# Decayed gated attention with normalisation and a top-8 expert-bias gate

A Trainium2 kernel in raw Bass, and a series of changes to it. Each change is traced through the code, then its result is given.

The kernel layer-normalises the input rows, transposes them on TensorE into `xh` and `xl`, and walks 32 steps of head pair and batch block, two heads per step. For each head it projects, applies SiLU, forms `scores` in `psS`, multiplies them by the decay table `D`, runs `mix` into `psO`, gates the result and accumulates the output projection in `yacc`; most fp32 operands are split into a high and a low part. The router picks eight experts per row and stores its gate in `gscr`, which the final tiles multiply in. Each engine has a `Lane` whose queue is built in traced order and played in a `Block`, and DMAs count on `Port` semaphores. `wait_list` turns the events passed to each instruction into `wait_ge` calls and drops those already implied, while each `Ring` hands out a slot together with the events of its last readers.

## The inputs

The reference program's inputs, by name, type and shape:

~~~text
L0_attn_hidden_states: float32 [4, 512, 512]
L0_attn_slope_rate: float32 [16, 1, 1]
L0_attn_w_qkv: float32 [6144, 512]
L0_attn_w_gate: float32 [2048, 512]
L0_attn_w_out: float32 [512, 2048]
L0_attn_norm_w: float32 [2048]
L0_ffn_router_weight: float32 [64, 512]
L0_ffn_router_bias: float32 [64]
L0_ffn_expert_bias: float32 [64, 512]
~~~

## The kernel

This version passes the check below.

~~~python
from contextlib import ExitStack
import numpy as np
import concourse.bass as bass
from concourse import mybir
ALU = mybir.AluOpType
ACT = mybir.ActivationFunctionType
F32 = mybir.dt.float32
F32R = mybir.dt.float32r
AX = mybir.AxisListType.X
P = 128
B, N, H = 4, 512, 512
NH, HD = 16, 128
KT = H // P
PAIRS = NH // 2
E = 64
TOP = 8
NX = 6
TAKEN = -3e38
WARM = 3
LN_EPS = 1e-5
RMS_EPS = 1e-6
QK0, VV, QK1, GG, OO = range(5)
QK = (QK0, QK1)
CW = (512, 384, 256, 128)
CP = (0, 512, 896, 1152)
CS = (0, 512, 1024, 1280)
class Lane:
    def __init__(self, sem):
        self.sem, self.count, self.queue, self.known = sem, 0, [], {}
    def wait_list(self, after):
        need = {}
        for ev in after:
            lane, v, _ = ev
            if self.known.get(lane, 0) >= v:
                continue
            if any(o is not ev and o[2].get(lane, 0) >= v and (o[0], o[1]) != (lane, v) for o in after):
                continue
            need[lane] = max(need.get(lane, 0), v)
        for lane, v, known in after:
            for k, kv in known.items():
                if self.known.get(k, 0) < kv:
                    self.known[k] = kv
            if self.known.get(lane, 0) < v:
                self.known[lane] = v
        return [(lane.sem, v) for lane, v in need.items()]
    def do(self, make, *after, mark=True):
        self.queue.append((self.wait_list([a for a in after if a]), make, (self.sem, 1) if mark else None))
        if not mark:
            return None
        self.count += 1
        known = dict(self.known)
        known[self] = self.count
        return (self, self.count, known)
    def dma(self, port, out, in_, *after):
        def make(eng):
            return eng.dma_start(out, in_)
        self.queue.append((self.wait_list([a for a in after if a]), make, (port.sem, 16)))
        port.count += 16
        known = dict(self.known)
        known[port] = port.count
        return (port, port.count, known)
    def play(self, eng):
        for waits, make, inc in self.queue:
            for sem, v in waits:
                eng.wait_ge(sem, v)
            ins = make(eng)
            if inc:
                ins.then_inc(*inc)
class Port:
    def __init__(self, sem):
        self.sem, self.count = sem, 0
class Ring:
    def __init__(self, n):
        self.free = [(i, ()) for i in range(n)]
    def take(self):
        return self.free.pop(0)
    def give(self, i, *evs):
        self.free.append((i, evs))
def build(nc, x, w, slope, norm_w, rw, rb, eb, ident_in, steps_in, out):
    gscr = nc.dram_tensor("gscr", (B * N, H), F32, kind="Internal").ap()
    dscr = nc.dram_tensor("dscr", (NH, P + N), F32, kind="Internal").ap()
    dtab = nc.dram_tensor("dtab", (NH, P, N), F32, kind="Internal").ap()
    with ExitStack() as ctx:
        def sb(name, shape, dt=F32):
            return ctx.enter_context(nc.sbuf_tensor(name, shape, dt))
        def sem(name):
            return ctx.enter_context(nc.semaphore(name))
        xh, xl = sb("xh", [P, 3, KT, N], F32R), sb("xl", [P, 3, KT, N], F32R)
        wh, wl = sb("wh", [P, 5, 1024], F32R), sb("wl", [P, 5, 1024], F32R)
        vh, vl = sb("vh", [P, 6, 256], F32R), sb("vl", [P, 6, 256], F32R)
        qh, ql = sb("qh", [P, N], F32R), sb("ql", [P, N], F32R)
        kh, kl = sb("kh", [P, N], F32R), sb("kl", [P, N], F32R)
        ph, pl = sb("ph", [P, 1280], F32R), sb("pl", [P, 1280], F32R)
        zh, zl = sb("zh", [P, 2, N], F32R), sb("zl", [P, 2, N], F32R)
        rhl = sb("rhl", [P, KT, 2 * E], F32R)
        eh, el = sb("eh", [P, H], F32R), sb("el", [P, H], F32R)
        whl, wT = sb("whl", [P, 2 * E], F32R), sb("wT", [P, P], F32R)
        raw = sb("raw", [P, 2, 1024])
        T = sb("T", [P, 4, N])
        D = sb("D", [P, 2, 2, N])
        sg = sb("sg", [P, 2, N])
        yacc = sb("yacc", [P, 2, 4, H])
        ss = sb("ss", [P, 2, N])
        sq = sb("sq", [P, 2, N])
        xs = sb("xs", [P, NX, H])
        lg = sb("lg", [P, 4, E])
        ex = sb("ex", [P, 4, E])
        en = sb("en", [P, 4, E])
        rest = sb("rest", [P, E])
        wt = sb("wt", [P, E])
        ident = sb("ident", [P, P])
        ebase = sb("ebase", [P, E])
        mhalf = sb("mhalf", [P, 4])
        ones = sb("ones", [P, 1])
        dexp = sb("dexp", [P, E])
        dval = sb("dval", [P, E])
        dzero = sb("dzero", [NH, P])
        sl = sb("sl", [P, 1])
        nw = sb("nw", [P, NH])
        rbias = sb("rbias", [P, 1])
        st = sb("st", [P, 4, 6])
        mv = sb("mv", [P, 16, 2])
        ve = sb("ve", [P, 16])
        rstd = sb("rstd", [P, 16])
        mx = sb("mx", [P, 4])
        top = sb("top", [P, TOP])
        es = sb("es", [P, 4])
        s8 = sb("s8", [P, 1])
        ra = sb("ra", [P, 16, 2])
        vo = sb("vo", [P, 2, 4])
        ro = sb("ro", [P, 2, 4])
        psR = ctx.enter_context(nc.psum_tensor("psR", [P, 4, 512], F32))
        psS = ctx.enter_context(nc.psum_tensor("psS", [P, 1536], F32))
        psO = ctx.enter_context(nc.psum_tensor("psO", [P, 512], F32))
        pe, act, dve, pool = (Lane(sem(n)) for n in ("pe_done", "act_done", "dve_done", "pool_done"))
        sp = Lane(None)
        xs_port = [Port(sem(f"xs{i}")) for i in range(NX)]
        raw_port = [Port(sem(f"raw{i}")) for i in range(2)]
        d_port = [Port(sem(f"d{i}")) for i in range(2)]
        y_port = [[Port(sem(f"y{i}_{t}")) for t in range(4)] for i in range(2)]
        dscr_port = Port(sem("dscr_w"))
        def once(name, dst, src, *after):
            return sp.dma(Port(sem(name)), dst, src, *after)
        ring = Ring(4)
        tring = Ring(4)
        xring = Ring(NX)
        rring = Ring(2)
        sqring = Ring(2)
        def f32(ap):
            return ap.bitcast(F32)
        def mm(o, l, r, start, stop):
            return lambda e: e.matmul(o, l, r, start=start, stop=stop)
        def group(o, ops, after, then={}):
            for i, (l, r) in enumerate(ops):
                ev = pe.do(mm(o, l, r, i == 0, i == len(ops) - 1), *(after if i == 0 else ()), *then.get(i, ()),
                           mark=i == len(ops) - 1)
            return ev
        ln_ev = {}
        def load_x(tt):
            i, free = xring.take()
            return i, sp.dma(xs_port[i], xs[:, i, :], x[tt * P:(tt + 1) * P, :], *free)
        def moments(tt, i, ld):
            return dve.do(lambda v: v.bn_stats(st[:, tt % 4, :], xs[:, i, :]), ld)
        def spread(tt, e):
            e = dve.do(lambda v: v.bn_aggr(mv[:, tt, :], st[:, tt % 4, :]), e)
            e = dve.do(lambda v: v.tensor_scalar(ve[:, tt:tt + 1], mv[:, tt, 1:2], LN_EPS, None, ALU.add), e)
            ln_ev[tt] = pool.do(lambda g: g.tensor_tensor(rstd[:, tt:tt + 1], ve[:, tt:tt + 1], mhalf[:, 0:1],
                                                          ALU.pow), e, mhalf_ev)
        def stat(tt, i, ld):
            spread(tt, moments(tt, i, ld))
        def normalise(tt, i, ld):
            return dve.do(lambda v: v.tensor_scalar(xs[:, i, :], xs[:, i, :], mv[:, tt, 0:1], rstd[:, tt:tt + 1],
                                                    ALU.subtract, ALU.mult), ld, ln_ev[tt])
        x_ready, x_hi, x_used = {}, {}, {}
        def turn(i, nx, in_psO=False):
            bank, free = (None, o_free[0]) if in_psO else ring.take()
            dst = psO if in_psO else psR[:, bank, :]
            for k in range(KT):
                ev = pe.do(lambda e, k=k: e.transpose(dst[:, k * P:(k + 1) * P], xs[:, i, k * P:(k + 1) * P],
                                                      ident[:, :]), *((nx, ident_ev) + free if k == 0 else ()),
                           mark=k == KT - 1)
            xring.give(i, ev)
            return bank, ev
        def place(tt, bank, ev, slot, prev_use=None):
            t = tt % 4
            src = (psO[:, :] if bank is None else psR[:, bank, :]).rearrange("p (k t) -> p k t", k=KT)
            dh, dl = xh[:, slot, :, t * P:(t + 1) * P], xl[:, slot, :, t * P:(t + 1) * P]
            hi = act.do(lambda a: a.activation(dh, src, ACT.Copy), ev, prev_use)
            lo = dve.do(lambda v: v.tensor_sub(dl, src, f32(dh)), hi)
            if bank is None:
                o_free[0] = (lo,)
            else:
                ring.give(bank, lo)
            x_ready[slot] = x_ready[(slot, t)] = lo
            x_hi[(slot, t)] = hi
        def xpose(tt, i, nx, slot, prev_use=None):
            place(tt, *turn(i, nx), slot, prev_use)
        seq = list(range(PAIRS)) + list(range(PAIRS - 2, -1, -1))
        to_load = [(0, p) for p in (VV, QK0, GG, QK1, OO)]
        to_load += [(wi, p) for wi in range(1, len(seq)) for p in (VV, QK0, GG, QK1, OO)]
        w_ready, w_hi, w_used, loaded = {}, {}, {}, {}
        def load_piece():
            if to_load:
                wi, piece = to_load.pop(0)
                i, free = rring.take()
                loaded[(wi, piece)] = i, sp.dma(raw_port[i], raw[:, i, :], w[seq[wi], piece], *free)
        def split_half(wi, piece, c):
            i, ld = loaded[(wi, piece)]
            cs = slice(c * 512, c * 512 + 512)
            w_hi[(piece, c)] = hi = act.do(lambda e: e.activation(wh[:, piece, cs], raw[:, i, cs], ACT.Copy),
                                           ld, w_used.get(piece))
            w_ready[(piece, c)] = lo = dve.do(
                lambda e: e.tensor_sub(wl[:, piece, cs], raw[:, i, cs], f32(wh[:, piece, cs])), hi)
            if c == 1:
                rring.give(i, lo)
                load_piece()
        def split_piece(wi, piece):
            split_half(wi, piece, 0)
            split_half(wi, piece, 1)
        d_ready, d_used = {}, {}
        dtab_ev = {}
        def shift_decay(p0, p1):
            src = bass.AP(tensor=dscr.tensor, offset=2 * p0 * (P + N) + P,
                          ap=[[P + N, 2 * (p1 - p0)], [-1, P], [1, N]])
            ev = once(f"dtab{p0}", dtab[2 * p0:2 * p1], src, *dscr_ev)
            for p in range(p0, p1):
                dtab_ev[p] = ev
        def load_decay(wi):
            p = seq[wi]
            d_ready[wi] = sp.dma(d_port[wi % 2], D[:, wi % 2, :, :],
                                 dtab[2 * p:2 * p + 2].rearrange("h j t -> j h t"), d_used.get(wi - 2), dtab_ev[p])
        def project(slot, piece, off):
            bank, free = ring.take()
            ws = [slice(off + k * P, off + (k + 1) * P) for k in range(KT)]
            ops = [(wh[:, piece, ws[k]], xh[:, slot, k, :]) for k in range(KT)]
            ops += [(wh[:, piece, ws[k]], xl[:, slot, k, :]) for k in range(KT)]
            ops += [(wl[:, piece, ws[k]], xh[:, slot, k, :]) for k in range(KT)]
            ev = group(psR[:, bank, :], ops, (x_ready[slot], w_ready[(piece, off // 512)]) + free)
            w_used[piece] = x_used[slot] = ev
            return bank, ev
        owed = []
        def settle():
            while owed:
                owed.pop(0)()
        def silu(bank, ev, hi_ap, lo_ap, done):
            t, free = tring.take()
            e = act.do(lambda a: a.activation(T[:, t, :], psR[:, bank, :], ACT.Sigmoid), ev, *free)
            e = dve.do(lambda v: v.tensor_mul(T[:, t, :], psR[:, bank, :], T[:, t, :]), e)
            ring.give(bank, e)
            settle()
            def split():
                hi = act.do(lambda a: a.activation(hi_ap, T[:, t, :], ACT.Copy), e)
                ready[done] = lo = dve.do(lambda v: v.tensor_sub(lo_ap, T[:, t, :], f32(hi_ap)), hi)
                tring.give(t, lo)
            owed.append(split)
        ready = {}
        def vslot(s, t):
            return (s % 2) * 2 + t if t < 2 else 2 + t
        def values(s, t0, slot):
            bank, free = ring.take()
            for j in range(2):
                tk = slice((t0 + j) * P, (t0 + j + 1) * P)
                wv = [slice(k * 256, k * 256 + 256) for k in range(KT)]
                ops = [(xh[:, slot, k, tk], wh[:, VV, wv[k]]) for k in range(KT)]
                ops += [(xh[:, slot, k, tk], wl[:, VV, wv[k]]) for k in range(KT)]
                ops += [(xl[:, slot, k, tk], wh[:, VV, wv[k]]) for k in range(KT)]
                if s == 0 and t0 == j == 0:
                    then = {0: (x_hi[(slot, 0)], w_hi[(VV, 0)]), 2: (w_hi[(VV, 1)],),
                            4: (w_ready[(VV, 1)],), 8: (x_ready[(slot, 0)],)}
                else:
                    then = {0: (x_ready[(slot, t0 + j)], w_ready[(VV, 1)])}
                ev = group(psR[:, bank, j * 256:j * 256 + 256], ops, free if j == 0 else (), then)
            w_used[VV] = x_used[slot] = ev
            i = vslot(s, t0)
            silu(bank, ev, vh[:, i:i + 2, :].rearrange("p t n -> p (t n)"),
                 vl[:, i:i + 2, :].rearrange("p t n -> p (t n)"), ("v", s, t0 // 2))
        s_free = [None]
        def scores(qk_ready):
            evs = []
            for c in range(4):
                ks, o = slice(c * P, (c + 1) * P), psS[:, CS[c]:CS[c] + CW[c]]
                ops = [(kh[:, ks], qh[:, c * P:]), (kh[:, ks], ql[:, c * P:]), (kl[:, ks], qh[:, c * P:])]
                evs.append(group(o, ops, (qk_ready, s_free[0]) if c == 0 else ()))
            return [evs[0], evs[1], evs[3], evs[3]]
        def decayed(evs, wi, hh):
            done, pend = [None] * 4, None
            def finish(c, t, e):
                o = slice(CP[c], CP[c] + CW[c])
                e = act.do(lambda a: a.activation(ph[:, o], T[:, t, :CW[c]], ACT.Copy), e)
                e = dve.do(lambda v: v.tensor_sub(pl[:, o], T[:, t, :CW[c]], f32(ph[:, o])), e)
                tring.give(t, e)
                done[c] = e
            def decay(c, t, free):
                return dve.do(lambda v: v.tensor_mul(T[:, t, :CW[c]], psS[:, CS[c]:CS[c] + CW[c]],
                                                     D[:, wi % 2, hh, :CW[c]]), evs[c], d_ready[wi], *free)
            for c in range(4):
                t, free = tring.take()
                e = decay(c, t, free)
                settle()
                if pend:
                    finish(*pend)
                pend = (c, t, e)
            s_free[0] = d_used[wi] = e
            finish(*pend)
            return done
        o_free, sg_free, ss_ev = [()], {}, {}
        def mix(s, hh, p_ready):
            for c in range(4):
                i, hs = vslot(s, c), slice(hh * P, hh * P + P)
                o, ps = psO[:, c * P:], slice(CP[c], CP[c] + CW[c])
                ops = [(vh[:, i, hs], ph[:, ps]), (vl[:, i, hs], ph[:, ps]), (vh[:, i, hs], pl[:, ps])]
                for j, (l, r) in enumerate(ops):
                    ev = pe.do(mm(o, l, r, c == 0 and j == 0, c == 3 and j == 2),
                               *((p_ready[c], ready[("v", s, c // 2)]) if j == 0 else ()),
                               *(o_free[0] if c == 0 and j == 0 else ()), mark=c == 3 and j == 2)
            return ev
        def gated(u, s, hh, head, ev, sig, first):
            t, free = tring.take()
            z = dve.do(lambda v: v.scalar_tensor_tensor(T[:, t, :], psO[:, :], nw[:, head:head + 1],
                                                        sg[:, u % 2, :], ALU.mult, ALU.mult),
                       ev, sig, nw_ev, *free)
            sg_free[u] = z
            def split():
                hi = act.do(lambda a: a.activation(zh[:, hh, :], T[:, t, :], ACT.Copy), z)
                ready["z"] = lo = dve.do(lambda v: v.tensor_sub(zl[:, hh, :], T[:, t, :], f32(zh[:, hh, :])), hi)
                tring.give(t, lo)
            settle()
            if u == 2 * S - 1:
                split()
            else:
                owed.append(split)
            j, qfree = sqring.take()
            q = act.do(lambda a: a.activation(sq[:, j, :], psO[:, :], ACT.Square), z, *qfree)
            o_free[0] = (z, q)
            y = s % 2
            if first:
                a = pool.do(lambda g: g.tensor_copy(ss[:, y, :], sq[:, j, :]), q, ss_ev.get(y))
            else:
                a = pool.do(lambda g: g.tensor_add(ss[:, y, :], ss[:, y, :], sq[:, j, :]), q, ss_ev.get(y))
            ss_ev[y] = a
            sqring.give(j, a)
        def gate(u, slot, hh):
            bank, ev = project(slot, GG, hh * 512)
            e = act.do(lambda a: a.activation(sg[:, u % 2, :], psR[:, bank, :], ACT.Sigmoid), ev, sg_free.get(u - 2))
            ring.give(bank, e)
            return e
        y_ev = {}
        def rms(y):
            for t in range(4):
                ev = pe.do(mm(psO[:, t:t + 1], ss[:, y, t * P:(t + 1) * P], ones[:, :], True, True),
                           *((ss_ev[y], ones_ev) + o_free[0] if t == 0 else ()), mark=t == 3)
            ss_ev[y] = ev
            e = dve.do(lambda v: v.tensor_scalar(vo[:, y, :], psO[:, 0:4], 1.0 / (NH * HD), RMS_EPS,
                                                 ALU.mult, ALU.add), ev)
            o_free[0] = (e,)
            rms_ev[y] = pool.do(lambda g: g.tensor_tensor(ro[:, y, :], vo[:, y, :], mhalf[:, :], ALU.pow),
                                e, mhalf_ev)
        rms_ev, held = {}, {}
        def out_tile(bank, t, heads, after):
            tk = slice(t * P, (t + 1) * P)
            for hh in heads:
                wo = slice(hh * 512, hh * 512 + 512)
                ops = [(zh[:, hh, tk], wh[:, OO, wo]), (zh[:, hh, tk], wl[:, OO, wo]), (zl[:, hh, tk], wh[:, OO, wo])]
                for j, (l, r) in enumerate(ops):
                    ev = pe.do(mm(psR[:, bank, :], l, r, hh == 0 and j == 0, hh == 1 and j == 2),
                               *(after if hh == heads[0] and j == 0 else ()), mark=j == 2)
            w_used[OO] = ev
            return ev
        def add_tile(y, t, bank, ev, first):
            acc = yacc[:, y, t, :]
            if first:
                e = dve.do(lambda v: v.tensor_copy(acc, psR[:, bank, :]), ev, y_ev.get((y, t)))
            else:
                e = dve.do(lambda v: v.tensor_add(acc, psR[:, bank, :], acc), ev, y_ev.get((y, t)))
            ring.give(bank, e)
            y_ev[(y, t)] = e
        def project_out(y, first):
            for t in range(4):
                bank, free = ring.take()
                ev = out_tile(bank, t, (0, 1), (ready["z"], w_ready[(OO, 1)]) + free)
                add_tile(y, t, bank, ev, first)
        def fetch(tt, where=xs):
            rows = slice(tt * P, (tt + 1) * P)
            if where is D:
                i, used = len(seq) % 2, d_used[len(seq) - 2]
                sp.dma(d_port[i], D[:, i, 0, :], x[rows, :], used)
                ld = sp.dma(d_port[i], D[:, i, 1, :], gscr[rows, :], g_ev[tt], used)
                held[tt] = D[:, i, 0, :], D[:, i, 1, :], (ld,), lambda e: None
            elif where is raw:
                i, free = rring.take()
                ld = sp.dma(raw_port[i], raw[:, i, 0:512], x[rows, :], *free)
                ld = sp.dma(raw_port[i], raw[:, i, 512:1024], gscr[rows, :], g_ev[tt], *free)
                held[tt] = raw[:, i, 0:512], raw[:, i, 512:1024], (ld,), lambda e: rring.give(i, e)
            else:
                i, ldx = load_x(tt)
                j, free = xring.take()
                ldg = sp.dma(xs_port[j], xs[:, j, :], gscr[rows, :], g_ev[tt], *free)
                def give(e):
                    xring.give(i, e)
                    xring.give(j, e)
                held[tt] = xs[:, i, :], xs[:, j, :], (ldx, ldg), give
        def finish_tile(y, tt):
            t = tt % 4
            acc = yacc[:, y, t, :]
            xt, gt, landed, give = held.pop(tt)
            e = dve.do(lambda v: v.scalar_tensor_tensor(acc, acc, ro[:, y, t:t + 1], gt, ALU.mult, ALU.mult),
                       y_ev[(y, t)], rms_ev[y], *landed)
            e = dve.do(lambda v: v.tensor_add(acc, acc, xt), e)
            give(e)
            y_ev[(y, t)] = sp.dma(y_port[y][t], out[tt * P:(tt + 1) * P, :], acc, e)
        def scale_tile(y, tt, bank, ev):
            acc = yacc[:, y, tt % 4, :]
            xt, gt, landed, give = held[tt]
            e = dve.do(lambda v: v.tensor_mul(acc, psR[:, bank, :], gt), ev, *landed)
            ring.give(bank, e)
            y_ev[(y, tt % 4)] = e
        def finish_scaled_tile(y, tt):
            t = tt % 4
            acc = yacc[:, y, t, :]
            xt, gt, landed, give = held.pop(tt)
            e = dve.do(lambda v: v.scalar_tensor_tensor(acc, acc, ro[:, y, t:t + 1], xt, ALU.mult, ALU.add),
                       y_ev[(y, t)], rms_ev[y])
            y_ev[(y, t)] = sp.dma(y_port[y][t], out[tt * P:(tt + 1) * P, :], acc, e)
        lg_ev, ex_ev, g_ev, rt = {}, {}, {}, {}
        def router_logits(b, slot):
            bank, free = ring.take()
            ops = [(rhl[:, k, :], xh[:, slot, k, :]) for k in range(KT)]
            ops += [(rhl[:, k, :], xl[:, slot, k, :]) for k in range(KT)]
            ev = group(psR[:, bank, :], ops, (x_ready[slot], r_ready) + free)
            x_used[slot] = ev
            t, tfree = xring.take()
            e = act.do(lambda a: a.activation(xs[:, t, :], psR[:, bank, :], ACT.Identity, bias=rbias[:, :]),
                       ev, rbias_ev, *tfree)
            ring.give(bank, e)
            rt["logits"] = t, e
        def router_shift(b):
            t, e = rt["logits"]
            bank2, free = ring.take()
            for k in range(4):
                ev = pe.do(lambda p, k=k: p.transpose(psR[:, bank2, k * P:(k + 1) * P], xs[:, t, k * P:(k + 1) * P],
                                                      ident[:, :]), *((e,) + free if k == 0 else ()), mark=k == 3)
            xring.give(t, ev)
            src = psR[:, bank2, :].rearrange("p (t e) -> p t e", t=4)
            e = act.do(lambda a: a.activation(en[:, :, :], src[:, :, E:2 * E], ACT.Copy), ev, rt.get("en_free"))
            e = dve.do(lambda v: v.tensor_add(lg[:, :, :], src[:, :, 0:E], en[:, :, :]), e, rt.get("top_done"))
            ring.give(bank2, e)
            e = dve.do(lambda v: v.tensor_reduce(mx[:, :], lg[:, :, :], AX, ALU.max), e, rt.get("mx"))
            for k in range(4):
                e2 = dve.do(lambda v, k=k: v.tensor_scalar(lg[:, k, :], lg[:, k, :], mx[:, k:k + 1], None,
                                                           ALU.subtract), e)
            rt["mx"] = e2
            lg_ev[b] = e2
        def router_exp(b):
            prev = rt.get("top_done")
            e1 = act.do(lambda a: a.activation(ex[:, :, :], lg[:, :, :], ACT.Sigmoid), lg_ev[b], prev)
            e2 = act.do(lambda a: a.activation(en[:, :, :], lg[:, :, :], ACT.Sigmoid, scale=-1.0), lg_ev[b], prev)
            e = dve.do(lambda v: v.reciprocal(en[:, :, :], en[:, :, :]), e2)
            ex_ev[b] = rt["en_free"] = e = dve.do(lambda v: v.tensor_mul(ex[:, :, :], ex[:, :, :], en[:, :, :]), e, e1)
            e = dve.do(lambda v: v.tensor_reduce(es[:, :], ex[:, :, :], AX, ALU.add), e, prev)
            rt["sums"] = dve.do(lambda v: v.reciprocal(ra[:, 4 * b:4 * b + 4, 1], es[:, :]), e)
        def router_top(tt):
            b, k = divmod(tt, 4)
            prev = rt.get("top_done")
            e = dve.do(lambda v: v.max(top[:, :], lg[:, k, :]), ex_ev[b], prev)
            e = dve.do(lambda v: v.match_replace(rest[:, :], top[:, :], lg[:, k, :], TAKEN), e)
            wv = dve.do(lambda v: v.scalar_tensor_tensor(wt[:, :], rest[:, :], TAKEN / 2, ex[:, k, :],
                                                         ALU.is_lt, ALU.mult), e)
            hi = act.do(lambda a: a.activation(whl[:, 0:E], wt[:, :], ACT.Copy), wv, rt.get("whl_free"))
            e = dve.do(lambda v: v.tensor_reduce(s8[:, :], wt[:, :], AX, ALU.add), wv)
            e = dve.do(lambda v: v.tensor_mul(ra[:, tt, 0:1], s8[:, :], ra[:, tt, 1:2]), e, rt["sums"])
            lo = dve.do(lambda v: v.tensor_sub(whl[:, E:2 * E], wt[:, :], f32(whl[:, 0:E])), hi)
            rt["top_done"] = rt["whl"] = lo
        def router_turn(tt):
            bank, free = ring.take()
            ev = pe.do(lambda p: p.transpose(psR[:, bank, 0:P], f32(whl[:, :]), ident[:, :]), rt["whl"], *free)
            rt["whl_free"] = ev
            e = act.do(lambda a: a.activation(wT[:, :], psR[:, bank, 0:P], ACT.Copy), ev, rt.get("wT_free"))
            ring.give(bank, e)
            rt["wT"] = e
        def router_out(tt, i, ld):
            bank, free = ring.take()
            ev = group(psR[:, bank, :], [(wT[:, :], eh[:, :]), (wT[:, :], el[:, :])], (rt["wT"], e_ready) + free)
            rt["wT_free"] = ev
            nx = normalise(tt, i, ld)
            t, tfree = tring.take()
            e = dve.do(lambda v: v.tensor_scalar(T[:, t, :], xs[:, i, :], ra[:, tt, 0:1], None, ALU.mult), nx, *tfree)
            e = dve.do(lambda v: v.scalar_tensor_tensor(T[:, t, :], psR[:, bank, :], ra[:, tt, 1:2], T[:, t, :],
                                                        ALU.mult, ALU.add), e, ev)
            ring.give(bank, e)
            sg_e = act.do(lambda a: a.activation(xs[:, i, :], T[:, t, :], ACT.Sigmoid), e)
            e = dve.do(lambda v: v.tensor_mul(xs[:, i, :], xs[:, i, :], T[:, t, :]), sg_e)
            tring.give(t, e)
            g_ev[tt] = sp.dma(xs_port[i], gscr[tt * P:(tt + 1) * P, :], xs[:, i, :], e)
            xring.give(i, g_ev[tt])
        mhalf_ev = pool.do(lambda g: g.memset(mhalf[:, :], -0.5))
        ebase_ev = pool.do(lambda g: g.memset(ebase[:, :], float(np.e)))
        ones_ev = pool.do(lambda g: g.memset(ones[:, :], 1.0))
        rzero_ev = pool.do(lambda g: g.memset(rbias[:, :], 0.0))
        z_ev = pool.do(lambda g: g.memset(dzero[:, :], 0.0))
        act.do(lambda a: a.activation(es[:, 0:1], ones[:, :], ACT.Sigmoid), ones_ev)
        first_x = [load_x(t) for t in range(4)]
        ident_ev = once("ident_in", ident[:, :], ident_in)
        load_piece()
        sl_ev = once("slope_in", sl[:, :], bass.AP(tensor=slope.tensor, offset=0, ap=[[1, NH], [0, 8], [1, 1]]))
        dexp_ev = once("steps_in", dexp[:, :], steps_in)
        load_piece()
        nw_ev = once("nw_in", nw[:, :], norm_w)
        rbias_ev = once("rb_in", rbias[0:E, :], rb, rzero_ev)
        second_x = [load_x(4 + t) for t in range(2)]
        idle, _ = tring.take()
        e = dve.do(lambda v: v.memset(T[:, idle, :], 0.0))
        for i in range(WARM):
            ev = pe.do(mm(psS[:, 0:512], T[:, idle, 0:P], T[:, idle, :], True, True), e)
        tring.give(idle, ev)
        m = [moments(t, *first_x[t]) for t in range(2)]
        normal, turned = [], []
        for t in range(4):
            spread(t, m[t])
            if t < 2:
                m.append(moments(t + 2, *first_x[t + 2]))
            if t > 0:
                normal.append(normalise(t - 1, *first_x[t - 1]))
                turned.append(turn(first_x[t - 1][0], normal[t - 1]))
        normal.append(normalise(3, *first_x[3]))
        turned.append(turn(first_x[3][0], normal[3], True))
        split_half(0, VV, 0)
        second_x += [load_x(6 + t) for t in range(2)]
        split_half(0, VV, 1)
        place(0, *turned[0], 0)
        place(1, *turned[1], 0)
        place(2, *turned[2], 0)
        place(3, *turned[3], 0)
        split_piece(0, QK0)
        e = pool.do(lambda g: g.tensor_scalar(dexp[:, :], dexp[:, :], sl[:, :], None, ALU.mult), sl_ev, dexp_ev)
        dval_ev = pool.do(lambda g: g.tensor_tensor(dval[:, :], ebase[:, :], dexp[:, :], ALU.pow), e, ebase_ev)
        for t in range(2):
            stat(4 + t, *second_x[t])
        split_piece(0, GG)
        dscr_ev = (
            sp.dma(dscr_port, bass.AP(tensor=dscr.tensor, offset=0, ap=[[P + N, NH], [1, P]]), dzero[:, :], z_ev),
            sp.dma(dscr_port, bass.AP(tensor=dscr.tensor, offset=P, ap=[[P + N, NH], [E, 8], [1, E]]), dval[:, :],
                   dval_ev),
        )
        shift_decay(0, 1)
        load_decay(0)
        order = [(p, b) for p in range(PAIRS) for b in (0, 1)]
        order += [(p, b) for p in range(PAIRS - 1, -1, -1) for b in (2, 3)]
        S = len(order)
        wi_of = [s // 2 if s < 16 else (s - 2) // 2 for s in range(S)]
        xslot = {0: 0, 1: 1, 2: 2, 3: 0}
        pend = {}
        def later(u, fn):
            pend.setdefault(u, []).append(fn)
        def prep_tile(tt, u, slot):
            later(u - 2.5, lambda: held.__setitem__(tt, load_x(tt)))
            later(u - 2, lambda: stat(tt, *held[tt]))
            later(u - 1, lambda: held.__setitem__(tt, (held[tt][0], normalise(tt, *held[tt]))))
            later(u, lambda: xpose(tt, *held[tt], slot, x_used.get(slot)))
        def router(b, u):
            slot = xslot[b]
            later(u, lambda: router_logits(b, slot))
            later(u + 1, lambda: router_shift(b))
            later(u + 2, lambda: router_exp(b))
            for t in range(4):
                tt, v = b * 4 + t, u + 3 + 2 * t
                later(v, lambda tt=tt: router_top(tt))
                later(v + 0.5, lambda tt=tt: held.__setitem__(tt, load_x(tt)))
                later(v + 1.2, lambda tt=tt: router_turn(tt))
                later(v + 1, lambda tt=tt: router_out(tt, *held[tt]))
        router(0, 4)
        router(1, 14)
        for t in range(4):
            prep_tile(8 + t, 19 + 2 * t, 2)
            prep_tile(12 + t, (30, 30, 31, 32)[t], 0)
        def finish(u, tt, after, where=xs):
            later(u + 0.5, lambda: fetch(tt, where))
            if after:
                later(after, lambda: finish_tile(tt // 4 % 2, tt))
        for t in range(4):
            finish(30 + t // 2, t, 31 + t // 2)
            finish(32 + t // 2, 4 + t, 33 + t // 2)
            finish(61, 8 + t, (62.9, 62.9, 63, None)[t], raw if t == 3 else xs)
            finish((61, 61, 62.4, 62.4)[t], 12 + t, None, (raw, D, xs, xs)[t])
        router(2, 34)
        router(3, 44)
        def load_router():
            i, free = xring.take()
            held["r"] = i, sp.dma(xs_port[i], xs[:, i, 0:KT * E], rw, *free)
            j, free = xring.take()
            ld = sp.dma(xs_port[j], xs[0:E, j, :], eb, *free)
            held["e"] = j, sp.dma(xs_port[j], xs[E:P, j, :], eb, ld)
        def split_router():
            nonlocal r_ready, e_ready
            i, ld = held.pop("r")
            src = xs[:, i, 0:KT * E].rearrange("p (k e) -> p k e", k=KT)
            hi = act.do(lambda a: a.activation(rhl[:, :, 0:E], src, ACT.Copy), ld)
            r_ready = dve.do(lambda v: v.tensor_sub(rhl[:, :, E:2 * E], src, f32(rhl[:, :, 0:E])), hi)
            xring.give(i, r_ready)
            j, ld = held.pop("e")
            hi = act.do(lambda a: a.activation(eh[:, :], xs[:, j, :], ACT.Copy), ld)
            e_ready = dve.do(lambda v: v.tensor_sub(el[:, :], xs[:, j, :], f32(eh[:, :])), hi)
            xring.give(j, e_ready)
        r_ready = e_ready = None
        later(1.5, load_router)
        later(3, split_router)
        def hook(u):
            for fn in pend.pop(u, ()):
                fn()
        p_ready = None
        sig = {}
        def finish_head(u):
            s, hh = divmod(u, 2)
            p, b = order[s]
            ev = mix(s, hh, p_ready)
            gated(u, s, hh, 2 * p + hh, ev, sig[u], p == (0 if s < 16 else PAIRS - 1) and hh == 0)
        for s in range(S):
            p, b = order[s]
            slot, wi = xslot[b], wi_of[s]
            new_pair = s > 0 and wi_of[s - 1] != wi
            last_of_pair = s + 1 < S and wi_of[s + 1] != wi
            for hh in range(2):
                u = 2 * s + hh
                hook(u - 0.1)
                if u == 0:
                    values(0, 0, slot)
                    values(0, 2, slot)
                bank, ev = project(slot, QK[hh], 0)
                silu(bank, ev, kh[:, :], kl[:, :], "k")
                if u == 0:
                    stat(6, *second_x[2])
                bank, ev = project(slot, QK[hh], 512)
                silu(bank, ev, qh[:, :], ql[:, :], "q")
                if u == 1:
                    sig[u] = gate(u, slot, hh)
                    for t in range(2):
                        xpose(4 + t, second_x[t][0], normal[t], 1)
                if u > 0:
                    finish_head(u - 1)
                if u == 1:
                    for t in range(2, 4):
                        xpose(4 + t, second_x[t][0], normal[t], 1)
                if new_pair and hh == 0:
                    split_piece(wi, GG)
                if last_of_pair and hh == 1:
                    split_piece(wi + 1, QK0)
                hook(u + 0.2)
                if s == 0 and hh == 0:
                    settle()
                    sig[u] = gate(u, slot, hh)
                    stat(7, *second_x[3])
                    split_piece(0, QK1)
                elif hh == 0:
                    values(s, 2, slot)
                elif s + 1 < S:
                    values(s + 1, 0, xslot[order[s + 1][1]])
                if u == 2 * S - 1:
                    sig[u] = gate(u, slot, hh)
                    settle()
                evs = scores(ready["q"])
                if u == 0:
                    normal = [normalise(4 + t, *second_x[t]) for t in range(4)]
                p_ready = decayed(evs, wi, hh)
                if 1 < u < 2 * S - 1:
                    sig[u] = gate(u, slot, hh)
                if new_pair:
                    split_piece(wi, (QK1, OO)[hh])
                if s == 0 and hh == 1:
                    split_piece(0, OO)
                if s == 0 and hh == 0:
                    shift_decay(1, PAIRS)
                if s == 0 and hh == 0 or new_pair and hh == 1:
                    if wi + 1 < len(seq):
                        load_decay(wi + 1)
                if hh == 0 and s > 0:
                    first, last = (0, PAIRS - 1) if s - 1 < 16 else (PAIRS - 1, 0)
                    project_out((s - 1) % 2, order[s - 1][0] == first)
                    if order[s - 1][0] == last:
                        rms((s - 1) % 2)
                if last_of_pair and hh == 0:
                    split_piece(wi + 1, VV)
                hook(u)
                hook(u + 0.5)
        y, b = (S - 1) % 2, order[S - 1][1]
        settle()
        tiles = [ring.take() for t in range(4)]
        for t, (bank, free) in enumerate(tiles):
            out_tile(bank, t, (0,), (ready["z"], w_ready[(OO, 1)]) + free)
        finish_head(2 * S - 1)
        finish_tile((S - 2) % 2, order[S - 2][1] * 4 + 3)
        for t, (bank, _) in enumerate(tiles):
            pe.do(mm(psR[:, bank, :], ident[:, :], yacc[:, y, t, :], False, False), y_ev[(y, t)], mark=False)
        for t, (bank, _) in enumerate(tiles):
            ev = out_tile(bank, t, (1,), (ready["z"],))
            scale_tile(y, b * 4 + t, bank, ev)
            if t == 0:
                rms(y)
        for t in range(4):
            finish_scaled_tile(y, b * 4 + t)
        assert not pend
        ends = [y_ev[(y, t)] for y in range(2) for t in range(4)]
        with nc.Block() as block:
            @block.tensor
            def _(e):
                pe.play(e)
            @block.scalar
            def _(e):
                act.play(e)
            @block.vector
            def _(e):
                dve.play(e)
            @block.gpsimd
            def _(e):
                pool.play(e)
            @block.sync
            def _(e):
                sp.play(e)
                for port in xs_port + [dscr_port]:
                    e.wait_ge(port.sem, port.count)
                for lane, v, _ in ends:
                    e.wait_ge(lane.sem, v)
def kernel(L0_attn_hidden_states, L0_attn_slope_rate, L0_attn_w_qkv, L0_attn_w_gate, L0_attn_w_out, L0_attn_norm_w,
           L0_ffn_router_weight, L0_ffn_router_bias, L0_ffn_expert_bias):
    import concourse.bacc as _bacc
    from concourse.bass_utils import run_bass_kernel_spmd as _run
    def as_np(a):
        return np.ascontiguousarray(np.asarray(a))
    wq = as_np(L0_attn_w_qkv).reshape(PAIRS, 2, 3, HD, KT, P)
    wg = as_np(L0_attn_w_gate).reshape(PAIRS, 2, HD, KT, P)
    wo = as_np(L0_attn_w_out).reshape(H, PAIRS, 2, HD)
    w = np.empty((PAIRS, 5, P, 1024), wq.dtype)
    for i, piece in enumerate(QK):
        w[:, piece, :, 0:512] = wq[:, i, 1].transpose(0, 3, 2, 1).reshape(PAIRS, P, 512)
        w[:, piece, :, 512:1024] = wq[:, i, 0].transpose(0, 3, 2, 1).reshape(PAIRS, P, 512)
    w[:, VV] = wq[:, :, 2].transpose(0, 4, 3, 1, 2).reshape(PAIRS, P, 1024)
    w[:, GG] = wg.transpose(0, 4, 1, 3, 2).reshape(PAIRS, P, 1024)
    w[:, OO] = wo.transpose(1, 3, 2, 0).reshape(PAIRS, P, 1024)
    arrays = {
        "x": as_np(L0_attn_hidden_states).reshape(B * N, H),
        "w": w,
        "slope": as_np(L0_attn_slope_rate).reshape(NH, 1),
        "norm_w": np.ascontiguousarray(as_np(L0_attn_norm_w).reshape(NH, HD).T),
        "rw": np.ascontiguousarray(as_np(L0_ffn_router_weight).reshape(E, KT, P).transpose(2, 1, 0)).reshape(P, KT * E),
        "rb": as_np(L0_ffn_router_bias).reshape(E, 1),
        "eb": as_np(L0_ffn_expert_bias),
        "ident_in": np.eye(P, dtype=np.float32),
        "steps_in": -np.tile(np.arange(N, dtype=np.float32).reshape(8, E), (NH, 1)),
    }
    nc = _bacc.Bacc("TRN2", target_bir_lowering=False, num_devices=1)
    args = {n: nc.dram_tensor(n, a.shape, mybir.dt.from_np(a.dtype), kind="ExternalInput").ap()
            for n, a in arrays.items()}
    out = nc.dram_tensor("out_0_dram", (B * N, H), F32, kind="ExternalOutput").ap()
    build(nc, **args, out=out)
    r = _run(nc, [arrays], core_ids=[0])
    return r.results[0]["out_0_dram"].reshape(B, N, H)
~~~

## The check

Each version is built for the chip and then run in the instruction-level simulator with its race detector on. The run must end, and the outputs must be finite and agree with the reference within bounds. A version can fail by a data race (a PSUM bank conflict among them), a semaphore race, a deadlock, NaN or inf, wrong values, a read of memory that it has not written, or a refusal by the build. The simulator fills memory that was never written with NaN and refuses most reads of bytes that still belong to an earlier tile.

## Change 1, to the kernel above

~~~diff
--- before.py
+++ after.py
@@ -632,12 +632,10 @@
                 silu(bank, ev, qh[:, :], ql[:, :], "q")
                 if u == 1:
                     sig[u] = gate(u, slot, hh)
-                    for t in range(2):
-                        xpose(4 + t, second_x[t][0], normal[t], 1)
                 if u > 0:
                     finish_head(u - 1)
                 if u == 1:
-                    for t in range(2, 4):
+                    for t in range(4):
                         xpose(4 + t, second_x[t][0], normal[t], 1)
                 if new_pair and hh == 0:
                     split_piece(wi, GG)
~~~

The change moves the `xpose` calls for tiles 4 and 5 from before `finish_head(0)` to after it, so that all four tiles are transposed together. Two things are to be checked: whether slot 1 of `xh` and `xl` is filled before `values` and `project` first read it, and whether each `psR` bank that the moved calls take from `ring` carries its last reader's event.

`values(s + 1, 0, xslot[order[s + 1][1]])` at `u == 1` is the first reader of slot 1, and it is traced below the four `xpose` calls. Its two groups wait for `x_ready[(1, 0)]` and `x_ready[(1, 1)]`, the `tensor_sub` events of tiles 4 and 5, each of which waits for the ACT copy into `xh`. `project` at `u == 2` waits for `x_ready[1]`, tile 7's `tensor_sub`. VectorE is a strict FIFO and each of its instructions raises `dve_done`, so that count covers tiles 4 to 6. Slot 1 is filled before it is read.

At `u == 1` the two projections and `gate` take banks 0, 1 and 2 and give each back, leaving `ring` as 3, 0, 1, 2. Tile 4 takes bank 3 with the Sigmoid event of `gate` at `u == 0`. Tile 5 takes bank 0 with the `tensor_mul` event of `silu`, which waits for the Sigmoid reading the same bank. `place` gives each bank back with `lo`, ordered after `hi`. Each first transpose waits on `free`, so every bank carries its last reader.

Verdict: it passes the check.

Result: the version passed the check.

## Change 2, to the kernel above

~~~diff
--- before.py
+++ after.py
@@ -87,14 +87,15 @@
             return ctx.enter_context(nc.semaphore(name))
         xh, xl = sb("xh", [P, 3, KT, N], F32R), sb("xl", [P, 3, KT, N], F32R)
         wh, wl = sb("wh", [P, 5, 1024], F32R), sb("wl", [P, 5, 1024], F32R)
-        vh, vl = sb("vh", [P, 6, 256], F32R), sb("vl", [P, 6, 256], F32R)
+        vh, vl = sb("vh", [P, 5, 256], F32R), sb("vl", [P, 5, 256], F32R)
         qh, ql = sb("qh", [P, N], F32R), sb("ql", [P, N], F32R)
-        kh, kl = sb("kh", [P, N], F32R), sb("kl", [P, N], F32R)
-        ph, pl = sb("ph", [P, 1280], F32R), sb("pl", [P, 1280], F32R)
+        kh, kl = sb("kh", [P, 384], F32R), sb("kl", [P, 384], F32R)
+        ph, pl = sb("ph", [P, 1152], F32R), sb("pl", [P, 1152], F32R)
         zh, zl = sb("zh", [P, 2, N], F32R), sb("zl", [P, 2, N], F32R)
         rhl = sb("rhl", [P, KT, 2 * E], F32R)
         eh, el = sb("eh", [P, H], F32R), sb("el", [P, H], F32R)
         whl, wT = sb("whl", [P, 2 * E], F32R), sb("wT", [P, P], F32R)
+        qf, kf, vf, pf = sb("qf", [P, N]), sb("kf", [P, N]), sb("vf", [P, 512]), sb("pf", [P, P])
         raw = sb("raw", [P, 2, 1024])
         T = sb("T", [P, 4, N])
         D = sb("D", [P, 2, 2, N])
@@ -242,16 +243,21 @@
         def settle():
             while owed:
                 owed.pop(0)()
-        def silu(bank, ev, hi_ap, lo_ap, done):
+        def silu(bank, ev, dst, hi_ap, lo_ap, done):
             t, free = tring.take()
             e = act.do(lambda a: a.activation(T[:, t, :], psR[:, bank, :], ACT.Sigmoid), ev, *free)
-            e = dve.do(lambda v: v.tensor_mul(T[:, t, :], psR[:, bank, :], T[:, t, :]), e)
+            full = T[:, t, :] if dst is None else dst[:, :]
+            e = dve.do(lambda v: v.tensor_mul(full, psR[:, bank, :], T[:, t, :]), e)
             ring.give(bank, e)
+            if dst is not None:
+                tring.give(t, e)
             settle()
             def split():
-                hi = act.do(lambda a: a.activation(hi_ap, T[:, t, :], ACT.Copy), e)
-                ready[done] = lo = dve.do(lambda v: v.tensor_sub(lo_ap, T[:, t, :], f32(hi_ap)), hi)
-                tring.give(t, lo)
+                src = full[:, 0:hi_ap.shape[1]]
+                hi = act.do(lambda a: a.activation(hi_ap, src, ACT.Copy), e)
+                ready[done] = lo = dve.do(lambda v: v.tensor_sub(lo_ap, src, f32(hi_ap)), hi)
+                if dst is None:
+                    tring.give(t, lo)
             owed.append(split)
         ready = {}
         def vslot(s, t):
@@ -271,15 +277,18 @@
                     then = {0: (x_ready[(slot, t0 + j)], w_ready[(VV, 1)])}
                 ev = group(psR[:, bank, j * 256:j * 256 + 256], ops, free if j == 0 else (), then)
             w_used[VV] = x_used[slot] = ev
-            i = vslot(s, t0)
-            silu(bank, ev, vh[:, i:i + 2, :].rearrange("p t n -> p (t n)"),
-                 vl[:, i:i + 2, :].rearrange("p t n -> p (t n)"), ("v", s, t0 // 2))
+            i = slice(vslot(s, t0), vslot(s, t0) + (2 if t0 == 0 else 1))
+            silu(bank, ev, None if t0 == 0 else vf, vh[:, i, :].rearrange("p t n -> p (t n)"),
+                 vl[:, i, :].rearrange("p t n -> p (t n)"), ("v", s, t0 // 2))
         s_free = [None]
         def scores(qk_ready):
             evs = []
             for c in range(4):
                 ks, o = slice(c * P, (c + 1) * P), psS[:, CS[c]:CS[c] + CW[c]]
-                ops = [(kh[:, ks], qh[:, c * P:]), (kh[:, ks], ql[:, c * P:]), (kl[:, ks], qh[:, c * P:])]
+                if c == 3:
+                    ops = [(kf[:, ks], qf[:, c * P:])]
+                else:
+                    ops = [(kh[:, ks], qh[:, c * P:]), (kh[:, ks], ql[:, c * P:]), (kl[:, ks], qh[:, c * P:])]
                 evs.append(group(o, ops, (qk_ready, s_free[0]) if c == 0 else ()))
             return [evs[0], evs[1], evs[3], evs[3]]
         def decayed(evs, wi, hh):
@@ -290,12 +299,12 @@
                 e = dve.do(lambda v: v.tensor_sub(pl[:, o], T[:, t, :CW[c]], f32(ph[:, o])), e)
                 tring.give(t, e)
                 done[c] = e
-            def decay(c, t, free):
-                return dve.do(lambda v: v.tensor_mul(T[:, t, :CW[c]], psS[:, CS[c]:CS[c] + CW[c]],
-                                                     D[:, wi % 2, hh, :CW[c]]), evs[c], d_ready[wi], *free)
-            for c in range(4):
+            def decay(c, dst, free=()):
+                return dve.do(lambda v: v.tensor_mul(dst, psS[:, CS[c]:CS[c] + CW[c]], D[:, wi % 2, hh, :CW[c]]),
+                              evs[c], d_ready[wi], *free)
+            for c in range(3):
                 t, free = tring.take()
-                e = decay(c, t, free)
+                e = decay(c, T[:, t, :CW[c]], free)
                 settle()
                 if pend:
                     finish(*pend)
@@ -306,13 +315,16 @@
         o_free, sg_free, ss_ev = [()], {}, {}
         def mix(s, hh, p_ready):
             for c in range(4):
-                i, hs = vslot(s, c), slice(hh * P, hh * P + P)
-                o, ps = psO[:, c * P:], slice(CP[c], CP[c] + CW[c])
-                ops = [(vh[:, i, hs], ph[:, ps]), (vl[:, i, hs], ph[:, ps]), (vh[:, i, hs], pl[:, ps])]
+                o = psO[:, c * P:]
+                if c == 3:
+                    ops = [(vf[:, 256 + hh * P:256 + hh * P + P], pf[:, :])]
+                else:
+                    i, hs, ps = vslot(s, c), slice(hh * P, hh * P + P), slice(CP[c], CP[c] + CW[c])
+                    ops = [(vh[:, i, hs], ph[:, ps]), (vl[:, i, hs], ph[:, ps]), (vh[:, i, hs], pl[:, ps])]
                 for j, (l, r) in enumerate(ops):
-                    ev = pe.do(mm(o, l, r, c == 0 and j == 0, c == 3 and j == 2),
+                    ev = pe.do(mm(o, l, r, c == 0 and j == 0, c == 3),
                                *((p_ready[c], ready[("v", s, c // 2)]) if j == 0 else ()),
-                               *(o_free[0] if c == 0 and j == 0 else ()), mark=c == 3 and j == 2)
+                               *(o_free[0] if c == 0 and j == 0 else ()), mark=c == 3)
             return ev
         def gated(u, s, hh, head, ev, sig, first):
             t, free = tring.take()
@@ -625,11 +637,11 @@
                     values(0, 0, slot)
                     values(0, 2, slot)
                 bank, ev = project(slot, QK[hh], 0)
-                silu(bank, ev, kh[:, :], kl[:, :], "k")
+                silu(bank, ev, kf, kh[:, :], kl[:, :], "k")
                 if u == 0:
                     stat(6, *second_x[2])
                 bank, ev = project(slot, QK[hh], 512)
-                silu(bank, ev, qh[:, :], ql[:, :], "q")
+                silu(bank, ev, qf, qh[:, :], ql[:, :], "q")
                 if u == 1:
                     sig[u] = gate(u, slot, hh)
                     for t in range(2):
~~~

The change gives the last key tile fp32 operands `qf`, `kf`, `vf` and `pf` with one matmul each, and shrinks `vh`, `vl`, `kh`, `kl`, `ph` and `pl`. Two things are to be checked: whether the shrunken buffers still hold every column and slot that `scores` and `mix` read, and whether `pf` holds the current head's decayed scores when `mix` reads it.

`vslot` gives tiles 0 and 1 the indices 0 to 3 and tile 2 the index 4. `values` with `t0 == 2` now slices one slot, and `mix` takes tile 3 from `vf[:, 256 + hh * P:256 + hh * P + P]`, so 5 slots suffice. For `c` below 3, `scores` reads `kh` columns up to 3 × 128 = 384, and `ph` ends at `CP[2] + CW[2]` = 896 + 256 = 1152. The shrunken buffers hold everything that is read.

`pf` stands in two lines: its allocation, and `mix`, where `pf[:, :]` is the moving operand. The loop in `decayed` is `for c in range(3)`, and each `decay` call there writes `T[:, t, :CW[c]]`. `done[3]` therefore stays `None`, and `do` filters it out with `[a for a in after if a]`.

At `u == 1`, `finish_head(0)` runs `mix`, and its `c == 3` matmul reads 128 columns of `pf` that hold no written byte. On a chip it would add a product with leftover SBUF contents, while the scores in `psS[:, 1280:1408]` go unused.

Verdict: it reads memory that it has not written, or goes out of bounds.

Result: the version read memory that it had not written, or went out of bounds.

~~~text
RuntimeError: Attempt to read data for sbuf tensor pf (id: 28) accessed memory that's uninitialized
~~~

## Change 3, to the kernel above

This one passes the check and is taken as given; a later change starts from it.

~~~diff
--- before.py
+++ after.py
@@ -430,7 +430,7 @@
             x_used[slot] = ev
             t, tfree = xring.take()
             e = act.do(lambda a: a.activation(xs[:, t, :], psR[:, bank, :], ACT.Identity, bias=rbias[:, :]),
-                       ev, rbias_ev, *tfree)
+                       ev, rbias_ev, rzero_ev, *tfree)
             ring.give(bank, e)
             rt["logits"] = t, e
         def router_shift(b):
~~~

## Change 4, on top of change 3

~~~diff
--- before.py
+++ after.py
@@ -227,6 +227,10 @@
                 dtab_ev[p] = ev
         def load_decay(wi):
             p = seq[wi]
+            if wi == 0:
+                src = bass.AP(tensor=dscr.tensor, offset=2 * p * (P + N) + P, ap=[[-1, P], [P + N, 2], [1, N]])
+                d_ready[wi] = sp.dma(d_port[0], D[:, 0, :, :], src, *dscr_ev)
+                return
             d_ready[wi] = sp.dma(d_port[wi % 2], D[:, wi % 2, :, :],
                                  dtab[2 * p:2 * p + 2].rearrange("h j t -> j h t"), d_used.get(wi - 2), dtab_ev[p])
         def project(slot, piece, off):
@@ -495,7 +499,7 @@
         mhalf_ev = pool.do(lambda g: g.memset(mhalf[:, :], -0.5))
         ebase_ev = pool.do(lambda g: g.memset(ebase[:, :], float(np.e)))
         ones_ev = pool.do(lambda g: g.memset(ones[:, :], 1.0))
-        rzero_ev = pool.do(lambda g: g.memset(rbias[:, :], 0.0))
+        rzero_ev = pool.do(lambda g: g.memset(rbias[E:P, :], 0.0))
         z_ev = pool.do(lambda g: g.memset(dzero[:, :], 0.0))
         act.do(lambda a: a.activation(es[:, 0:1], ones[:, :], ACT.Sigmoid), ones_ev)
         first_x = [load_x(t) for t in range(4)]
@@ -505,7 +509,7 @@
         dexp_ev = once("steps_in", dexp[:, :], steps_in)
         load_piece()
         nw_ev = once("nw_in", nw[:, :], norm_w)
-        rbias_ev = once("rb_in", rbias[0:E, :], rb, rzero_ev)
+        rbias_ev = once("rb_in", rbias[0:E, :], rb)
         second_x = [load_x(4 + t) for t in range(2)]
         idle, _ = tring.take()
         e = dve.do(lambda v: v.memset(T[:, idle, :], 0.0))
@@ -541,7 +545,6 @@
             sp.dma(dscr_port, bass.AP(tensor=dscr.tensor, offset=P, ap=[[P + N, NH], [E, 8], [1, E]]), dval[:, :],
                    dval_ev),
         )
-        shift_decay(0, 1)
         load_decay(0)
         order = [(p, b) for p in range(PAIRS) for b in (0, 1)]
         order += [(p, b) for p in range(PAIRS - 1, -1, -1) for b in (2, 3)]
@@ -667,7 +670,7 @@
                 if s == 0 and hh == 1:
                     split_piece(0, OO)
                 if s == 0 and hh == 0:
-                    shift_decay(1, PAIRS)
+                    shift_decay(0, PAIRS)
                 if s == 0 and hh == 0 or new_pair and hh == 1:
                     if wi + 1 < len(seq):
                         load_decay(wi + 1)
~~~

The change limits the `rbias` memset to `rbias[E:P, :]`, drops the `rb_in` wait, loads the first `D` directly from `dscr`, and builds all of `dtab` in one later DMA. Two things are to be checked: whether `load_decay(0)` reads the shifted rows after both `dscr` writes have landed, and whether `router_logits` waits for the writers of both parts of `rbias`.

`dscr_ev` holds two events on `dscr_port`, at 16 and 32. `wait_list` drops the first as implied and keeps 32, so the new DMA starts after both writes have landed. Its elements run from 128 − 127 = 1 to 128 + 640 + 511 = 1279, inside the first two rows, and carry the intended decay values.

The memset now covers partitions 64 to 127 and `rb_in` covers 0 to 63, so the two are disjoint. The activation waits for 16 on `rb_in`. `rzero_ev` is `pool_done` 4, and ACT's earlier `place` copies already follow, through the transposes and `normalise`, the Pool `pow` that makes that count 6. Both writers are covered.

The source pattern is `ap=[[-1, P], [P + N, 2], [1, N]]`, matched to the 128 partitions of `D[:, 0, :, :]`, so its dim 0 steps by −1. The build accepts a backward step through DRAM only in a later dim; `shift_decay` has `[-1, P]` second, behind `[P + N, 2 * (p1 - p0)]`. The build refuses the DMA that `load_decay(0)` queues.

Verdict: the build refuses it.

Result: the version was refused by the build.

~~~text
ValueError: I-12329: neuron-cc cannot compile the DMA traced at kernel.py:56. Its source access pattern on dscr is [[-1, 128], [640, 2], [1, 512]] ([step, count] in elements, after Bass reshaped it to match the other side), starting at element 128. Dim 0 has a step of -1, and only a later dim may step backwards through DRAM. Issue one DMA for each step of dim 0, or copy in forward order and reorder afterwards (a matmul with a flipped identity reverses the partitions of finite values).
  line 756, in kernel: r = _run(nc, [arrays], core_ids=[0])
~~~

## Change 5, to the kernel above

~~~diff
--- before.py
+++ after.py
@@ -505,7 +505,7 @@
         dexp_ev = once("steps_in", dexp[:, :], steps_in)
         load_piece()
         nw_ev = once("nw_in", nw[:, :], norm_w)
-        rbias_ev = once("rb_in", rbias[0:E, :], rb, rzero_ev)
+        rbias_ev = once("rb_in", rbias[0:E, :], rb)
         second_x = [load_x(4 + t) for t in range(2)]
         idle, _ = tring.take()
         e = dve.do(lambda v: v.memset(T[:, idle, :], 0.0))
~~~

The change removes `rzero_ev` from the events that the `rb_in` DMA into `rbias[0:E, :]` waits for. Two things are to be checked: whether the Pool memset of `rbias` and the `rb_in` DMA are ordered on the partitions that both write, and whether the activation in `router_logits` is ordered after the memset for `rbias[E:P, :]`.

`rzero_ev = pool.do(lambda g: g.memset(rbias[:, :], 0.0))` is the fourth increment of `pool_done` and writes all 128 partitions. The `rb_in` DMA writes partitions 0 to 63 of the same tensor. With no event passed, `wait_list` returns an empty list and `play` emits no `wait_ge` before it. The SP entries ahead of it are four `load_x`, two `load_piece` and the `ident_in`, `slope_in`, `steps_in` and `nw_in` loads; their ring slots are fresh with empty `free`, so none of them waits either.

The Trainium skill's page "Trainium Architecture — The Big Picture" says that engines run in parallel and synchronise only through semaphores. The two writes to partitions 0 to 63 are therefore unordered, and a late memset would erase the router bias.

For `rbias[E:P, :]`, ACT's `place` copies wait for transposes, these for `normalise`, and that for the Pool `pow` at count 6, past the memset's 4. The activation does follow the memset. It also waits for 16 on `rb_in`, but this leaves open which write landed last, so the data race stands.

Verdict: it fails with a data race.

Result: the version failed with a data race.

~~~text
RaceCondition: Single-core race (core 0)
WRITE(rbias) without proper synchronization with prior op WRITE(rbias) which is Pool instruction #8, but this WRITE is only synchronized with Pool instructions through #4. The current op is SDMA packets on HWDGE queue of SP (qSPDynamicHW) engines 0,1,2,3,4,5,6,7,8,9,10,11,12,13,14,15 (#10 on engine 0).
Prior Instruction I-12092 :  PL Memset out=[dt.float32@rbias_set:[[1, 128], [1, 1]]] mode=Const constant=0  update:S[pool_done]++1
Current Instruction I-12312 :  SP DMACopy out=[dt.float32@rbias_set:[[1, 64], [1, 1]]] in=[dt.float32@rb_set:[[1, 64], [1, 1]]] queue=qSPDynamicHW mode=Copy oob_is_err=True cce_op=AluOpType.bypass single_packet=False ant_dge_precooked=False  update:S[rb_in]+=16
~~~
